# A change to a kernel

A Trainium2 kernel in Tile for eight cores. Each change is traced through the code before it is run; then its result is given, and at the end why.

## The inputs

From the reference program:

~~~python
kernel_name = 'mk_prb_d1_jaxref_r8_49486a'
~~~

The reference program's inputs, by name, type and shape, before any split over the cores:

~~~text
L0_attn_hidden_states: bfloat16 [2, 1024, 512]
L0_attn_up_w: bfloat16 [128, 512]
L0_attn_gate_w: bfloat16 [128, 512]
L0_attn_local_point: bfloat16 [128]
L0_attn_local_approx_output: bfloat16 [512, 128]
L0_attn_fuse_weight: bfloat16 [512, 128, 6]
L0_attn_discount_factor: bfloat16 [6]
L0_attn_ffn_gate_w: bfloat16 [1248, 512]
L0_attn_ffn_up_w: bfloat16 [1248, 512]
L0_attn_ffn_down_w: bfloat16 [512, 1248]
L0_ffn_w_gate: bfloat16 [1376, 512]
L0_ffn_w_up: bfloat16 [1376, 512]
L0_ffn_w_down: bfloat16 [512, 1376]
L0_ffn_s_gate: bfloat16 [1]
L0_ffn_s_up: bfloat16 [1]
L0_ffn_s_down: bfloat16 [1]
~~~

## The kernel

This version passes the check below.

~~~python
import math
from contextlib import ExitStack
import concourse.bass as bass
import concourse.masks as masks
from concourse import mybir
from concourse.libnrt import PhysicalAddress, get_dma_mask_from_physical, logical_to_physical_core_id
AX = ("core_a", "core_b", "hbm")
BF = mybir.dt.bfloat16
F32 = mybir.dt.float32
I16 = mybir.dt.int16
A = mybir.AluOpType
ACTF = mybir.ActivationFunctionType
XAX = mybir.AxisListType.X
ET = mybir.EngineType
H = 512
KT = 4
F1 = 1248
F2 = 1376
CH = 344
S7 = math.sqrt(7.0)
EPS = 1e-5
GROUP = [list(range(8))]
def input_shard_spec():
    return {"L0_attn_hidden_states": (None, AX, None)}
def kernel(tc, ins, outs):
    nc = tc.nc
    out = outs[0]
    x_d = ins["L0_attn_hidden_states"]
    V, S, G, P = nc.vector, nc.scalar, nc.gpsimd, nc.tensor
    def after(later, earlier):
        tc.add_manual_dep(
            later.ins, earlier.ins.name,
            mybir.DependencyInfo(mybir.DependencyClass.Sync, mybir.DependencyReason.DATA),
            reason="order",
        )
    with ExitStack() as es:
        wp = es.enter_context(tc.sbuf_pool(name="wp", bufs=1))
        sp = es.enter_context(tc.sbuf_pool(name="sp", bufs=1))
        rot = es.enter_context(tc.sbuf_pool(name="rot", bufs=3))
        tip = es.enter_context(tc.sbuf_pool(name="tip", bufs=4))
        work = es.enter_context(tc.psum_pool(name="work", bufs=4))
        accp = es.enter_context(tc.psum_pool(name="accp", bufs=2))
        d2p = es.enter_context(tc.psum_pool(name="d2p", bufs=2))
        es.enter_context(tc.manual_schedule(engines={ET.PE, ET.Activation, ET.DVE, ET.SP, ET.Pool}))
        def wt(shape, dt, name):
            return wp.tile(shape, dt, name=name)
        def st(shape, name, dt=F32):
            return sp.tile(shape, dt, name=name)
        SH = F2 * H // 8
        SHF = SH // 128
        xb = wt([128, 2, H], BF, "xb")
        shard = wt([128, 3, SHF], BF, "shard")
        gnat = wt([128, H], BF, "gnat")
        unat = wt([128, H], BF, "unat")
        lnat = wt([128, 4, 128], BF, "lnat")
        fnat = wt([128, 4, 768], BF, "fnat")
        for t in range(2):
            nc.sync.dma_start(out=xb[:, t, :], in_=x_d[t, :, :])
        nc.sync.dma_start(out=gnat[:], in_=ins["L0_attn_gate_w"][:, :])
        def load_shard(eng, pid, i, k):
            eng.dma_start(
                out=shard[:, i, :],
                in_=ins[k][:, :].flatten()[bass.ds(pid * SH, SH)].rearrange("(p f) -> p f", p=128),
            )
        pid_a = S.partition_id()
        pid_s = nc.sync.partition_id()
        load_shard(nc.scalar, pid_a, 0, "L0_ffn_w_gate")
        load_shard(nc.scalar, pid_a, 1, "L0_ffn_w_up")
        load_shard(nc.sync, pid_s, 2, "L0_ffn_w_down")
        nc.sync.dma_start(out=unat[:], in_=ins["L0_attn_up_w"][:, :])
        nc.sync.dma_start(
            out=lnat[:], in_=ins["L0_attn_local_approx_output"].rearrange("(p a) s -> p a s", a=4)
        )
        f_src = ins["L0_attn_fuse_weight"].rearrange("(h p a) s g -> h p a (s g)", h=2, a=2)
        nc.sync.dma_start(out=fnat[:, 0:2, :], in_=f_src[0])
        wz = wt([128, 512], BF, "wz")
        V.memset(wz[:].bitcast(F32), 0.0)
        ones = st([128, 128], "ones")
        V.memset(ones[:], 1.0)
        tb = st([128, 2], "tb")
        S.activation(tb[:, 0:1], ones[:, 0:1], ACTF.Silu)
        ident = st([128, 128], "ident", BF)
        masks.make_identity(nc, ident[:])
        mhalf = st([128, 2], "mhalf")
        G.memset(mhalf[:], -0.5)
        ecst = st([128, 6], "ecst")
        G.memset(ecst[:], math.e)
        lp = st([128, 1], "lp", BF)
        disc = st([128, 6], "disc", BF)
        G.dma_start(out=disc[:], in_=ins["L0_attn_discount_factor"][:].partition_broadcast(128))
        G.dma_start(out=lp[:], in_=ins["L0_attn_local_point"].rearrange("(p o) -> p o", o=1))
        sc3 = st([128, 3], "sc3", BF)
        for i, k in enumerate(("L0_ffn_s_gate", "L0_ffn_s_up", "L0_ffn_s_down")):
            G.dma_start(out=sc3[:, i : i + 1], in_=ins[k][:].partition_broadcast(128))
        warm = work.tile([128, 512], F32, name="warm", tag="w")
        for i in range(10):
            P.matmul(warm[:], lhsT=wz[:, 0:128], rhs=wz[:], start=True, stop=True)
        allp = st([128, 8, 5], "allp")
        with tc.collective(replica_groups=GROUP, shared_outs=[allp[:]], sems=1) as cc:
            stt = st([128, 2, 6], "stt")
            mv = st([128, 2, 2], "mv")
            ve = st([128, 2], "ve")
            rstd = st([128, 2], "rstd")
            rm = st([128, 6], "rm")
            cm = st([128, 6], "cm")
            lpf = st([128, 1], "lpf")
            junk = wt([128, H], BF, "junk")
            junk2 = wt([128, SHF], BF, "junk2")
            part = st([128, 5], "part")
            sa = st([128, 2], "sa")
            xn = wt([128, 2, H], BF, "xn")
            def abs_dev(t):
                S.activation(
                    junk[:], xb[:, t, :], ACTF.Abs, scale=-1.0, bias=mv[:, t, 0:1], accum_out=sa[:, t : t + 1]
                )
            for t in range(2):
                V.bn_stats(out=stt[:, t, :], in_=xb[:, t, :])
                V.bn_aggr(out=mv[:, t, :], in_=stt[:, t, :])
            V.tensor_scalar(rm[:, 0:1], disc[:, 0:1], -1.0, None, A.mult)
            V.tensor_scalar(ve[:], mv[:, :, 1], EPS, None, A.add)
            V.tensor_tensor(rm[:, 1:6], disc[:, 0:5], disc[:, 1:6], A.subtract)
            V.tensor_copy(lpf[:], lp[:])
            G.tensor_tensor(rstd[:], ve[:], mhalf[:], A.pow)
            C0, C1 = 500, 240
            abs_dev(0)
            S.activation(junk2[:, 0:C0], shard[:, 0, 0:C0], ACTF.Abs, accum_out=part[:, 0:1])
            S.activation(junk2[:, 0:C1], shard[:, 1, 0:C1], ACTF.Abs, accum_out=part[:, 1:2])
            S.activation(junk2[:], shard[:, 2, :], ACTF.Abs, accum_out=part[:, 2:3])
            V.tensor_reduce(part[:, 3:4], shard[:, 0, C0:SHF], XAX, A.add, apply_absolute_value=True)
            V.tensor_reduce(part[:, 4:5], shard[:, 1, C1:SHF], XAX, A.add, apply_absolute_value=True)
            for t in range(2):
                done = V.tensor_scalar(
                    xn[:, t, :], xb[:, t, :], mv[:, t, 0:1], rstd[:, t : t + 1], A.subtract, A.mult
                )
            after(nc.sync.dma_start(out=fnat[:, 2:4, :], in_=f_src[1]), done)
            cc.remote_dma_broadcast_einops(allp[:], part[:], remote_sem=cc.sems[0], repeat="R p f -> S p R f")
            cc.wait_inc(cc.sems[0], 16, acquire=[allp[:]])
        G.tensor_tensor(cm[:], ecst[:], rm[:], A.pow)
        def ptile():
            return work.tile([128, KT, 128], BF, name="pt", tag="w")
        xnT = wt([128, KT, 256], BF, "xnT")
        gtT = wt([128, KT, 128], BF, "gtT")
        upT = wt([128, KT, 128], BF, "upT")
        fT = wt([128, 6, H], BF, "fT")
        laoT = wt([128, H], BF, "laoT")
        fv = fnat[:].rearrange("p a (s g) -> p a g s", g=6)
        def lao_tr():
            pt = ptile()
            for a in range(4):
                P.transpose(pt[:, a, :], lnat[:, a, :], ident[:])
            S.copy(laoT[:].rearrange("s (p a) -> s a p", a=4), pt[:])
        def fuse_tr(h, g):
            pt = ptile()
            for i in range(4):
                P.transpose(pt[:, i, :], fv[:, 2 * h + i % 2, g + i // 2, :], ident[:])
            S.copy(
                fT[:, g : g + 2, 256 * h : 256 * h + 256].rearrange("s g (p a) -> s g a p", a=2),
                pt[:].rearrange("s (g a) p -> s g a p", a=2),
            )
        def gu_tr(src, dst, eng):
            pt = ptile()
            for k in range(KT):
                P.transpose(pt[:, k, :], src[:, 128 * k : 128 * k + 128], ident[:])
            eng(dst[:], pt[:])
        gu_tr(gnat, gtT, S.copy)
        abs_dev(1)
        for t in range(2):
            pt = ptile()
            for k in range(KT):
                P.transpose(pt[:, k, :], xn[:, t, 128 * k : 128 * k + 128], ident[:])
            V.tensor_copy(xnT[:, :, 128 * t : 128 * t + 128], pt[:])
        gu_tr(unat, upT, V.tensor_copy)
        ga = work.tile([128, 256], F32, name="ga", tag="w")
        ua = work.tile([128, 256], F32, name="ua", tag="w")
        for k in range(KT):
            P.matmul(ga[:], lhsT=gtT[:, k, :], rhs=xnT[:, k, :], start=k == 0, stop=k == KT - 1)
        for k in range(KT):
            P.matmul(ua[:], lhsT=upT[:, k, :], rhs=xnT[:, k, :], start=k == 0, stop=k == KT - 1)
        beta = st([128, 2], "beta")
        qsx = st([128, 2], "qsx")
        tot = st([128, 5], "tot")
        dl = wt([128, 256], F32, "dl")
        V.scalar_tensor_tensor(beta[:], sa[:], 1.0 / H, rstd[:], A.mult, A.mult)
        V.tensor_scalar(dl[:], ga[:], lpf[:], None, A.subtract)
        V.tensor_scalar(qsx[:], beta[:], EPS, None, A.add)
        V.reciprocal(qsx[:], qsx[:])
        f1g = wt([128, KT, F1], BF, "f1g")
        f1u = wt([128, KT, F1], BF, "f1u")
        f1d = wt([128, 10, H], BF, "f1d")
        f2g = wt([128, KT, F2], BF, "f2g")
        f2u = wt([128, KT, F2], BF, "f2u")
        f2d = wt([128, 11, H], BF, "f2d")
        qb = wt([128, 2, 1408], BF, "qb")
        qT = wt([128, 2, 11, 128], BF, "qT")
        T = nc.sync.dma_start_transpose
        for a, b in ((0, 688), (688, 1376)):
            for w, k in ((f2g, "L0_ffn_w_gate"), (f2u, "L0_ffn_w_up")):
                T(out=w[:, :, a:b], in_=ins[k][a:b, :])
        for a, b in ((0, 640), (640, 1248)):
            for w, k in ((f1g, "L0_attn_ffn_gate_w"), (f1u, "L0_attn_ffn_up_w")):
                T(out=w[:, :, a:b], in_=ins[k][a:b, :])
        T(out=f2d[:, 0:5, :], in_=ins["L0_ffn_w_down"][:, 0:640])
        T(out=f2d[:, 5:11, :], in_=ins["L0_ffn_w_down"][:, 608:F2])
        dk = wt([128, 256], F32, "dk")
        tm = wt([128, 7, 256], BF, "tm")
        xqi = wt([128, 2, H], I16, "xqi")
        xq = wt([128, 2, H], BF, "xq")
        xqT = wt([128, KT, 256], BF, "xqT")
        wm = st([128, 3], "wm")
        rs = st([128, 3], "rs")
        gcuc = st([128, 2, 2], "gcuc")
        gc, uc = gcuc[:, 0, :], gcuc[:, 1, :]
        auc = st([128, 2], "auc")
        def power(m):
            V.scalar_tensor_tensor(
                tm[:, m + 1, :], tm[:, m, :], cm[:, m : m + 1], (dk if m == 4 else dl)[:], A.mult, A.mult
            )
        S.copy(tm[:, 0, :], ua[:])
        lao_tr()
        V.scalar_tensor_tensor(qsx[:], qsx[:], S7, rstd[:], A.mult, A.mult)
        for t in range(2):
            G.tensor_scalar(xqi[:, t, :], xb[:, t, :], mv[:, t, 0:1], qsx[:, t : t + 1], A.subtract, A.mult)
        power(0)
        V.scalar_tensor_tensor(dk[:], dl[:], -2.5, dl[:], A.is_ge, A.mult)
        power(1)
        V.scalar_tensor_tensor(dk[:], dl[:], 2.5, dk[:], A.is_le, A.mult)
        power(2)
        for g in (0, 2, 4):
            fuse_tr(0, g)
        acc = [accp.tile([128, H], F32, name="acc%d" % t, tag="acc") for t in range(2)]
        def attn(g, lo=0, hi=512):
            for t in range(2):
                w = laoT[:, lo:hi] if g == 0 else fT[:, g - 1, lo:hi]
                P.matmul(acc[t][:, lo:hi], lhsT=tm[:, g, 128 * t : 128 * t + 128], rhs=w, start=g == 0, stop=g == 6)
        attn(0)
        attn(1, 0, 256)
        psw = work.tile([128, 40], F32, name="psw", tag="w")
        P.matmul(psw[:], lhsT=ones[:], rhs=allp[:].rearrange("p r c -> p (r c)"), start=True, stop=True)
        V.tensor_reduce(tot[:], psw[:].rearrange("p (r c) -> p c r", c=5), XAX, A.add)
        power(3)
        V.tensor_scalar(xq[:, 0, :], xqi[:, 0, :], -8.0, 7.0, A.max, A.min)
        V.tensor_tensor(tot[:, 0:2], tot[:, 0:2], tot[:, 3:5], A.add)
        power(4)
        V.tensor_scalar(wm[:], tot[:, 0:3], 1.0 / (F2 * H), None, A.mult)
        power(5)
        V.tensor_scalar(rs[:], wm[:], EPS, None, A.add)
        V.reciprocal(rs[:], rs[:])
        G.tensor_tensor(wm[:], wm[:], sc3[:], A.mult)
        G.tensor_scalar(gc, beta[:], wm[:, 0:1], None, A.mult)
        G.tensor_scalar(uc, beta[:], wm[:, 1:2], None, A.mult)
        d2 = [d2p.tile([128, H], F32, name="d2_0", tag="d2")]
        def ternA(w, i, act=False):
            n = w.shape[1] * w.shape[2]
            tmp = tip.tile([128, 1536], I16, name="ti")
            tv = tmp[:, 0:n].rearrange("p (a b) -> p a b", a=w.shape[1])
            if act:
                S.activation(tv, w, ACTF.Copy, scale=rs[:, i : i + 1])
            else:
                V.tensor_scalar(tv, w, rs[:, i : i + 1], None, A.mult)
            return tv
        def ternB(w, tv):
            V.tensor_scalar(w, tv, -1.0, 1.0, A.max, A.min)
        def tern2(w, i, c, act=(False, False)):
            ws = [w[:, :, CH * j : CH * j + CH] for j in (c, c + 1)]
            tv = [ternA(x, i, y) for x, y in zip(ws, act)]
            for x, y in zip(ws, tv):
                ternB(x, y)
        s2 = wt([128, 2, F2], F32, "s2")
        def f2mm(w, c, t):
            ps = work.tile([128, 512], F32, name="ps2", tag="w")
            for k in range(KT):
                P.matmul(
                    ps[:, 0:CH], lhsT=xqT[:, k, 128 * t : 128 * t + 128], rhs=w[:, k, CH * c : CH * c + CH],
                    start=k == 0, stop=k == KT - 1,
                )
            return ps
        def xq_tr(t):
            pt = ptile()
            for k in range(KT):
                P.transpose(pt[:, k, :], xq[:, t, 128 * k : 128 * k + 128], ident[:])
            S.copy(xqT[:, :, 128 * t : 128 * t + 128], pt[:])
        attn(2, 0, 256)
        fuse_tr(1, 0)
        attn(3, 0, 256)
        fuse_tr(1, 2)
        attn(1, 256, 512)
        attn(2, 256, 512)
        fuse_tr(1, 4)
        attn(4, 0, 256)
        attn(3, 256, 512)
        attn(4, 256, 512)
        xq_tr(0)
        for g in (5, 6):
            attn(g)
        rr = {}
        def gate_relu(c):
            for t in range(2):
                ps = f2mm(f2g, c, t)
                rr[c, t] = rot.tile([128, CH], F32, name="r2", bufs=6)
                S.activation(rr[c, t][:], ps[:, 0:CH], ACTF.Relu, scale=gc[:, t : t + 1])
        def gate_sq(c, pool=False):
            for t in range(2):
                dst, r = s2[:, t, CH * c : CH * c + CH], rr[c, t]
                if pool:
                    G.tensor_tensor(dst, r[:], r[:], A.mult)
                else:
                    S.activation(dst, r[:], ACTF.Square)
        G.memset(qb[:, :, 640:672], 0.0)
        oscl = st([128, 2], "oscl")
        mx = st([128, 2, 4], "mx")
        gam = st([128, 2], "gam")
        qs = st([128, 2], "qs")
        def up(c):
            cs = slice(CH * c, CH * c + CH)
            for t in range(2):
                ps = f2mm(f2u, c, t)
                V.tensor_tensor(s2[:, t, cs], ps[:, 0:CH], s2[:, t, cs], A.mult)
            for t in range(2):
                V.tensor_reduce(mx[:, t, c : c + 1], s2[:, t, cs], XAX, A.max, apply_absolute_value=True)
        g0, g1 = f2g[:, :, 0:CH], f2g[:, :, CH : 2 * CH]
        ti0 = ternA(g0, 0)
        V.tensor_scalar(xq[:, 1, :], xqi[:, 1, :], -8.0, 7.0, A.max, A.min)
        ternB(g0, ti0)
        ti1 = ternA(g1, 0)
        xq_tr(1)
        ternB(g1, ti1)
        gate_relu(0)
        gate_sq(0, pool=True)
        tern2(f2u, 1, 0)
        gate_relu(1)
        gate_sq(1)
        tern2(f2g, 0, 2)
        up(0)
        up(1)
        tern2(f2u, 1, 2, act=(True, True))
        gate_relu(2)
        gate_relu(3)
        gate_sq(2)
        gate_sq(3, pool=True)
        V.scalar_tensor_tensor(auc[:], uc, -1.0, uc, A.mult, A.max)
        up(2)
        up(3)
        V.tensor_reduce(gam[:], mx[:], XAX, A.max)
        V.tensor_tensor(gam[:], gam[:], auc[:], A.mult)
        V.tensor_scalar(qs[:], gam[:], EPS, None, A.add)
        V.reciprocal(qs[:], qs[:])
        V.scalar_tensor_tensor(qs[:], qs[:], 127.0, uc, A.mult, A.mult)
        V.tensor_scalar(oscl[:], gam[:], wm[:, 2:3], 1.0 / 127.0, A.mult, A.mult)
        qi = [rot.tile([128, F2], I16, name="qi") for t in range(2)]
        def quantA(t):
            V.tensor_scalar(qi[t][:], s2[:, t, :], qs[:, t : t + 1], None, A.mult)
        def quantB(t):
            V.tensor_scalar(qb[:, t, 0:640], qi[t][:, 0:640], -128.0, 127.0, A.max, A.min)
            V.tensor_scalar(qb[:, t, 672:1408], qi[t][:, 640:F2], -128.0, 127.0, A.max, A.min)
        accs = [wt([128, H], F32, "accs%d" % t) for t in range(2)]
        h1 = wt([128, 10, 256], BF, "h1")
        fd_src = ins["L0_attn_ffn_down_w"]
        for j in range(10):
            a = 128 * j if j < 5 else 128 * j - 32
            ps = work.tile([128, 512], F32, name="ps1", tag="w")
            for k in range(KT):
                P.matmul(ps[:, 0:256], lhsT=f1g[:, k, a : a + 128], rhs=xnT[:, k, :], start=k == 0, stop=k == KT - 1)
            for k in range(KT):
                P.matmul(ps[:, 256:512], lhsT=f1u[:, k, a : a + 128], rhs=xnT[:, k, :], start=k == 0, stop=k == KT - 1)
            sg = rot.tile([128, 256], F32, name="sg")
            S.activation(sg[:], ps[:, 0:256], ACTF.Silu)
            V.tensor_tensor(h1[:, j, :], ps[:, 256:512], sg[:], A.mult)
            if j == 0:
                quantA(0)
            if j == 1:
                quantB(0)
                S.activation(qi[1][:, 0:688], s2[:, 1, 0:688], ACTF.Copy, scale=qs[:, 1:2])
            if j == 2:
                S.activation(qi[1][:, 688:F2], s2[:, 1, 688:F2], ACTF.Copy, scale=qs[:, 1:2])
            if j == 3:
                quantB(1)
                T(out=qT[:, 0, :, :], in_=qb[:, 0, :])
                T(out=f1d[:, 0:5, :], in_=fd_src[:, 0:640])
                T(out=f1d[:, 5:10, :], in_=fd_src[:, 608:F1])
                T(out=qT[:, 1, :, :], in_=qb[:, 1, :])
            if j in (3, 4):
                V.tensor_tensor(accs[j - 3][:], acc[j - 3][:], xb[:, j - 3, :], A.add)
            if j == 5:
                V.memset(h1[0:32, 5, :], 0.0)
                pend = [ternA(f2d[:, 0:2, :], 2, act=True)]
            if j == 6:
                pend.append(ternA(f2d[:, 2:4, :], 2, act=True))
                ternB(f2d[:, 0:2, :], pend[0])
                pend.append(ternA(f2d[:, 4:5, :], 2))
                ternB(f2d[:, 4:5, :], pend[2])
            if j == 7:
                ternB(f2d[:, 2:4, :], pend[1])
                pend = [ternA(f2d[:, a:b, :], 2) for a, b in ((5, 8), (8, 11))]
                ternB(f2d[:, 5:8, :], pend[0])
            if j == 8:
                ternB(f2d[:, 8:11, :], pend[1])
        pieces = [(0, 0, 256), (0, 256, 512), (1, 0, 256), (1, 256, 512)]
        ev = []
        for i, (t, lo, hi) in enumerate(pieces):
            e = wt([128, 8, hi - lo], BF, "ev%d" % i)
            G.memset(e[:, 1:8, :].bitcast(F32), 0.0)
            ev.append(e)
        fin = [work.tile([128, 256], F32, name="fin%d" % i, tag="w") for i in range(4)]
        def f1down(i, j0, j1):
            t, lo, hi = pieces[i]
            for j in range(j0, j1):
                P.matmul(
                    fin[i][:], lhsT=h1[:, j, 128 * t : 128 * t + 128], rhs=f1d[:, j, lo:hi],
                    start=j == 0, stop=j == 9,
                )
        def ffn2down(dst, t, lo, hi):
            for j in range(11):
                P.matmul(dst, lhsT=qT[:, t, j, :], rhs=f2d[:, j, lo:hi], start=j == 0, stop=j == 10)
        with tc.collective(replica_groups=GROUP, shared_outs=[e[:, 1:8, :] for e in ev], sems=len(pieces)) as cc:
            def send(i):
                e, sem = ev[i], cc.sems[i]
                t, lo, hi = pieces[i]
                for arm in tc.SwitchCoreId([ET.Pool, ET.SP], n=128):
                    lg = int(arm.logical)
                    r = lg % 8
                    mine = arm.pa.phys
                    def phys(rank):
                        return logical_to_physical_core_id(lg - r + rank, arm.node_id_4, trn_type="TRN2")
                    if r != 0:
                        pa = PhysicalAddress.from_phys(phys(0), node_id=arm.node_id_4)
                        cc.remote_dma(
                            e[:, r, :], e[:, 0, :], remote_sem=sem, pid=pa.pnc, routing_id=pa.rid,
                            dma_engine_mask=get_dma_mask_from_physical(mine, phys(0)),
                        )
                    else:
                        nc.sync.dma_start(out=out[t, 0:128, lo:hi], in_=e[:, 0, :])
                        if i == 0:
                            cc.wait_entry_barrier(synchronizes=[x[:, 1:8, :] for x in ev])
                        n = sum(bin(get_dma_mask_from_physical(phys(k), mine)).count("1") for k in range(1, 8))
                        cc.wait_inc(sem, n, acquire=[e[:, 1:8, :]])
                        nc.sync.dma_start(
                            out=out[t, 128:1024, lo:hi].rearrange("(r p) f -> p r f", p=128), in_=e[:, 1:8, :]
                        )
            def combine(src, t, lo, hi):
                V.scalar_tensor_tensor(
                    accs[t][:, lo:hi], src, oscl[:, t : t + 1], accs[t][:, lo:hi], A.mult, A.add
                )
            def finish(i):
                t, lo, hi = pieces[i]
                V.tensor_tensor(ev[i][:, 0, :], fin[i][:], accs[t][:, lo:hi], A.add)
                send(i)
            ffn2down(d2[0][:], 0, 0, 512)
            combine(d2[0][:], 0, 0, 512)
            for i in range(3):
                f1down(i, 0, 5)
            for i in range(2):
                f1down(i, 5, 10)
                finish(i)
            for i in range(2, 4):
                t, lo, hi = pieces[i]
                if i == 3:
                    f1down(i, 0, 5)
                dh = accp.tile([128, 256], F32, name="dh%d" % i, tag="acc")
                ffn2down(dh[:], t, lo, hi)
                combine(dh[:], t, lo, hi)
                f1down(i, 5, 10)
                finish(i)
~~~

## The check

Each version is built for the chip and then run in the instruction-level simulator with its race detector on. The run must end, and the outputs must be finite and agree with the reference within bounds. A version can fail by a data race, a semaphore race, a deadlock, NaN or inf, wrong values, a read of memory that it has not written, or a refusal by the build. The simulator fills memory that was never written with NaN and refuses most reads of bytes that still belong to an earlier tile. Tile gives a tile its slot at its first write; tiles of one tag take their slots in the order in which the code first writes them, while other ready work may be reordered; a deadlock over slots is found when the kernel is built.

## Change 1, to the kernel above

~~~diff
--- before.py
+++ after.py
@@ -89,13 +89,25 @@
         disc = st([128, 6], "disc", BF)
         G.dma_start(out=disc[:], in_=ins["L0_attn_discount_factor"][:].partition_broadcast(128))
         G.dma_start(out=lp[:], in_=ins["L0_attn_local_point"].rearrange("(p o) -> p o", o=1))
-        sc3 = st([128, 3], "sc3", BF)
-        for i, k in enumerate(("L0_ffn_s_gate", "L0_ffn_s_up", "L0_ffn_s_down")):
-            G.dma_start(out=sc3[:, i : i + 1], in_=ins[k][:].partition_broadcast(128))
+        ones_b = st([128, 2], "ones_b", BF)
+        V.memset(ones_b[:], 1.0)
+        def ptile():
+            return work.tile([128, KT, 128], BF, name="pt", tag="w")
+        gtT = wt([128, KT, 128], BF, "gtT")
+        upT = wt([128, KT, 128], BF, "upT")
+        def gu_tr(src, dst, eng):
+            pt = ptile()
+            for k in range(KT):
+                P.transpose(pt[:, k, :], src[:, 128 * k : 128 * k + 128], ident[:])
+            eng(dst[:], pt[:])
         warm = work.tile([128, 512], F32, name="warm", tag="w")
-        for i in range(10):
-            P.matmul(warm[:], lhsT=wz[:, 0:128], rhs=wz[:], start=True, stop=True)
-        allp = st([128, 8, 5], "allp")
+        def warmup(n):
+            for _ in range(n):
+                P.matmul(warm[:], lhsT=wz[:, 0:128], rhs=wz[:], start=True, stop=True)
+        warmup(6)
+        gu_tr(gnat, gtT, S.copy)
+        warmup(2)
+        allp = st([128, 8, 3], "allp")
         with tc.collective(replica_groups=GROUP, shared_outs=[allp[:]], sems=1) as cc:
             stt = st([128, 2, 6], "stt")
             mv = st([128, 2, 2], "mv")
@@ -106,7 +118,9 @@
             lpf = st([128, 1], "lpf")
             junk = wt([128, H], BF, "junk")
             junk2 = wt([128, SHF], BF, "junk2")
-            part = st([128, 5], "part")
+            part = st([128, 3], "part")
+            absw = wt([128, 2, SHF], BF, "absw")
+            pss = d2p.tile([128, 2], F32, name="pss", tag="d2")
             sa = st([128, 2], "sa")
             xn = wt([128, 2, H], BF, "xn")
             def abs_dev(t):
@@ -115,32 +129,39 @@
                 )
             for t in range(2):
                 V.bn_stats(out=stt[:, t, :], in_=xb[:, t, :])
+            for t in range(2):
                 V.bn_aggr(out=mv[:, t, :], in_=stt[:, t, :])
             V.tensor_scalar(rm[:, 0:1], disc[:, 0:1], -1.0, None, A.mult)
             V.tensor_scalar(ve[:], mv[:, :, 1], EPS, None, A.add)
-            V.tensor_tensor(rm[:, 1:6], disc[:, 0:5], disc[:, 1:6], A.subtract)
-            V.tensor_copy(lpf[:], lp[:])
             G.tensor_tensor(rstd[:], ve[:], mhalf[:], A.pow)
-            C0, C1 = 500, 240
             abs_dev(0)
-            S.activation(junk2[:, 0:C0], shard[:, 0, 0:C0], ACTF.Abs, accum_out=part[:, 0:1])
-            S.activation(junk2[:, 0:C1], shard[:, 1, 0:C1], ACTF.Abs, accum_out=part[:, 1:2])
             S.activation(junk2[:], shard[:, 2, :], ACTF.Abs, accum_out=part[:, 2:3])
-            V.tensor_reduce(part[:, 3:4], shard[:, 0, C0:SHF], XAX, A.add, apply_absolute_value=True)
-            V.tensor_reduce(part[:, 4:5], shard[:, 1, C1:SHF], XAX, A.add, apply_absolute_value=True)
+            abs_dev(1)
+            for i in range(2):
+                V.tensor_scalar(absw[:, i, :].bitcast(I16), shard[:, i, :].bitcast(I16), 0x7FFF, None, A.bitwise_and)
+                if i == 0:
+                    V.tensor_tensor(rm[:, 1:6], disc[:, 0:5], disc[:, 1:6], A.subtract)
+                    V.tensor_copy(lpf[:], lp[:])
+                for c in (0, 640, 128, 256, 384, 512):
+                    n = min(128, SHF - c)
+                    P.matmul(
+                        pss[0:n, i : i + 1], lhsT=absw[:, i, c : c + n], rhs=ones_b[:, 0:1],
+                        start=c == 0, stop=c == 512,
+                    )
             for t in range(2):
                 done = V.tensor_scalar(
                     xn[:, t, :], xb[:, t, :], mv[:, t, 0:1], rstd[:, t : t + 1], A.subtract, A.mult
                 )
+                if t == 0:
+                    V.tensor_copy(part[:, 0:2], pss[:])
             after(nc.sync.dma_start(out=fnat[:, 2:4, :], in_=f_src[1]), done)
             cc.remote_dma_broadcast_einops(allp[:], part[:], remote_sem=cc.sems[0], repeat="R p f -> S p R f")
             cc.wait_inc(cc.sems[0], 16, acquire=[allp[:]])
         G.tensor_tensor(cm[:], ecst[:], rm[:], A.pow)
-        def ptile():
-            return work.tile([128, KT, 128], BF, name="pt", tag="w")
+        sc3 = st([128, 3], "sc3", BF)
+        for i, k in enumerate(("L0_ffn_s_gate", "L0_ffn_s_up", "L0_ffn_s_down")):
+            G.dma_start(out=sc3[:, i : i + 1], in_=ins[k][:].partition_broadcast(128))
         xnT = wt([128, KT, 256], BF, "xnT")
-        gtT = wt([128, KT, 128], BF, "gtT")
-        upT = wt([128, KT, 128], BF, "upT")
         fT = wt([128, 6, H], BF, "fT")
         laoT = wt([128, H], BF, "laoT")
         fv = fnat[:].rearrange("p a (s g) -> p a g s", g=6)
@@ -157,19 +178,13 @@
                 fT[:, g : g + 2, 256 * h : 256 * h + 256].rearrange("s g (p a) -> s g a p", a=2),
                 pt[:].rearrange("s (g a) p -> s g a p", a=2),
             )
-        def gu_tr(src, dst, eng):
-            pt = ptile()
-            for k in range(KT):
-                P.transpose(pt[:, k, :], src[:, 128 * k : 128 * k + 128], ident[:])
-            eng(dst[:], pt[:])
-        gu_tr(gnat, gtT, S.copy)
-        abs_dev(1)
         for t in range(2):
             pt = ptile()
             for k in range(KT):
                 P.transpose(pt[:, k, :], xn[:, t, 128 * k : 128 * k + 128], ident[:])
             V.tensor_copy(xnT[:, :, 128 * t : 128 * t + 128], pt[:])
-        gu_tr(unat, upT, V.tensor_copy)
+        gu_tr(unat, upT, S.copy)
+        lao_tr()
         ga = work.tile([128, 256], F32, name="ga", tag="w")
         ua = work.tile([128, 256], F32, name="ua", tag="w")
         for k in range(KT):
@@ -178,7 +193,7 @@
             P.matmul(ua[:], lhsT=upT[:, k, :], rhs=xnT[:, k, :], start=k == 0, stop=k == KT - 1)
         beta = st([128, 2], "beta")
         qsx = st([128, 2], "qsx")
-        tot = st([128, 5], "tot")
+        tot = st([128, 3], "tot")
         dl = wt([128, 256], F32, "dl")
         V.scalar_tensor_tensor(beta[:], sa[:], 1.0 / H, rstd[:], A.mult, A.mult)
         V.tensor_scalar(dl[:], ga[:], lpf[:], None, A.subtract)
@@ -196,11 +211,10 @@
         for a, b in ((0, 688), (688, 1376)):
             for w, k in ((f2g, "L0_ffn_w_gate"), (f2u, "L0_ffn_w_up")):
                 T(out=w[:, :, a:b], in_=ins[k][a:b, :])
+        T(out=f1g[:], in_=ins["L0_attn_ffn_gate_w"][:, :])
         for a, b in ((0, 640), (640, 1248)):
-            for w, k in ((f1g, "L0_attn_ffn_gate_w"), (f1u, "L0_attn_ffn_up_w")):
-                T(out=w[:, :, a:b], in_=ins[k][a:b, :])
-        T(out=f2d[:, 0:5, :], in_=ins["L0_ffn_w_down"][:, 0:640])
-        T(out=f2d[:, 5:11, :], in_=ins["L0_ffn_w_down"][:, 608:F2])
+            T(out=f1u[:, :, a:b], in_=ins["L0_attn_ffn_up_w"][a:b, :])
+        T(out=f1d[:, 0:5, :], in_=ins["L0_attn_ffn_down_w"][:, 0:640])
         dk = wt([128, 256], F32, "dk")
         tm = wt([128, 7, 256], BF, "tm")
         xqi = wt([128, 2, H], I16, "xqi")
@@ -216,17 +230,19 @@
                 tm[:, m + 1, :], tm[:, m, :], cm[:, m : m + 1], (dk if m == 4 else dl)[:], A.mult, A.mult
             )
         S.copy(tm[:, 0, :], ua[:])
-        lao_tr()
         V.scalar_tensor_tensor(qsx[:], qsx[:], S7, rstd[:], A.mult, A.mult)
-        for t in range(2):
-            G.tensor_scalar(xqi[:, t, :], xb[:, t, :], mv[:, t, 0:1], qsx[:, t : t + 1], A.subtract, A.mult)
+        def xq_int(eng, t):
+            eng.tensor_scalar(xqi[:, t, :], xb[:, t, :], mv[:, t, 0:1], qsx[:, t : t + 1], A.subtract, A.mult)
+        keep = wt([128, 256], F32, "keep")
+        xq_int(G, 0)
         power(0)
-        V.scalar_tensor_tensor(dk[:], dl[:], -2.5, dl[:], A.is_ge, A.mult)
         power(1)
-        V.scalar_tensor_tensor(dk[:], dl[:], 2.5, dk[:], A.is_le, A.mult)
         power(2)
-        for g in (0, 2, 4):
-            fuse_tr(0, g)
+        V.scalar_tensor_tensor(dk[:], keep[:], 2.5, dl[:], A.is_le, A.mult)
+        fuse_tr(0, 0)
+        S.activation(keep[:], dl[:], ACTF.Abs)
+        fuse_tr(0, 2)
+        fuse_tr(0, 4)
         acc = [accp.tile([128, H], F32, name="acc%d" % t, tag="acc") for t in range(2)]
         def attn(g, lo=0, hi=512):
             for t in range(2):
@@ -234,17 +250,18 @@
                 P.matmul(acc[t][:, lo:hi], lhsT=tm[:, g, 128 * t : 128 * t + 128], rhs=w, start=g == 0, stop=g == 6)
         attn(0)
         attn(1, 0, 256)
-        psw = work.tile([128, 40], F32, name="psw", tag="w")
+        psw = work.tile([128, 24], F32, name="psw", tag="w")
         P.matmul(psw[:], lhsT=ones[:], rhs=allp[:].rearrange("p r c -> p (r c)"), start=True, stop=True)
-        V.tensor_reduce(tot[:], psw[:].rearrange("p (r c) -> p c r", c=5), XAX, A.add)
+        V.tensor_reduce(tot[:], psw[:].rearrange("p (r c) -> p c r", c=3), XAX, A.add)
         power(3)
+        V.tensor_scalar(wm[:], tot[:], 1.0 / (F2 * H), None, A.mult)
+        power(4)
+        V.tensor_scalar(rs[:], wm[:], EPS, None, A.add)
+        power(5)
+        V.reciprocal(rs[:], rs[:])
+        xq_int(V, 1)
         V.tensor_scalar(xq[:, 0, :], xqi[:, 0, :], -8.0, 7.0, A.max, A.min)
-        V.tensor_tensor(tot[:, 0:2], tot[:, 0:2], tot[:, 3:5], A.add)
-        power(4)
-        V.tensor_scalar(wm[:], tot[:, 0:3], 1.0 / (F2 * H), None, A.mult)
-        power(5)
-        V.tensor_scalar(rs[:], wm[:], EPS, None, A.add)
-        V.reciprocal(rs[:], rs[:])
+        V.tensor_scalar(xq[:, 1, :], xqi[:, 1, :], -8.0, 7.0, A.max, A.min)
         G.tensor_tensor(wm[:], wm[:], sc3[:], A.mult)
         G.tensor_scalar(gc, beta[:], wm[:, 0:1], None, A.mult)
         G.tensor_scalar(uc, beta[:], wm[:, 1:2], None, A.mult)
@@ -319,7 +336,6 @@
                 V.tensor_reduce(mx[:, t, c : c + 1], s2[:, t, cs], XAX, A.max, apply_absolute_value=True)
         g0, g1 = f2g[:, :, 0:CH], f2g[:, :, CH : 2 * CH]
         ti0 = ternA(g0, 0)
-        V.tensor_scalar(xq[:, 1, :], xqi[:, 1, :], -8.0, 7.0, A.max, A.min)
         ternB(g0, ti0)
         ti1 = ternA(g1, 0)
         xq_tr(1)
@@ -354,14 +370,27 @@
             V.tensor_scalar(qb[:, t, 672:1408], qi[t][:, 640:F2], -128.0, 127.0, A.max, A.min)
         accs = [wt([128, H], F32, "accs%d" % t) for t in range(2)]
         h1 = wt([128, 10, 256], BF, "h1")
-        fd_src = ins["L0_attn_ffn_down_w"]
+        ps1 = {}
+        def f1mm(j, half):
+            a = 128 * j if j < 5 else 128 * j - 32
+            if half == 0:
+                pool, tag = (d2p, "d2") if j == 3 else (work, "w")
+                ps1[j] = pool.tile([128, 512], F32, name="ps1", tag=tag)
+            w = (f1g, f1u)[half]
+            for k in range(KT):
+                P.matmul(
+                    ps1[j][:, 256 * half : 256 * half + 256], lhsT=w[:, k, a : a + 128], rhs=xnT[:, k, :],
+                    start=k == 0, stop=k == KT - 1,
+                )
+        for j in range(3):
+            f1mm(j, 0)
         for j in range(10):
-            a = 128 * j if j < 5 else 128 * j - 32
-            ps = work.tile([128, 512], F32, name="ps1", tag="w")
-            for k in range(KT):
-                P.matmul(ps[:, 0:256], lhsT=f1g[:, k, a : a + 128], rhs=xnT[:, k, :], start=k == 0, stop=k == KT - 1)
-            for k in range(KT):
-                P.matmul(ps[:, 256:512], lhsT=f1u[:, k, a : a + 128], rhs=xnT[:, k, :], start=k == 0, stop=k == KT - 1)
+            if j == 0:
+                f1mm(3, 0)
+            elif 4 <= j + 2 < 10:
+                f1mm(j + 2, 0)
+            f1mm(j, 1)
+            ps = ps1[j]
             sg = rot.tile([128, 256], F32, name="sg")
             S.activation(sg[:], ps[:, 0:256], ACTF.Silu)
             V.tensor_tensor(h1[:, j, :], ps[:, 256:512], sg[:], A.mult)
@@ -375,25 +404,14 @@
             if j == 3:
                 quantB(1)
                 T(out=qT[:, 0, :, :], in_=qb[:, 0, :])
-                T(out=f1d[:, 0:5, :], in_=fd_src[:, 0:640])
-                T(out=f1d[:, 5:10, :], in_=fd_src[:, 608:F1])
+                T(out=f2d[:, 0:5, :], in_=ins["L0_ffn_w_down"][:, 0:640])
                 T(out=qT[:, 1, :, :], in_=qb[:, 1, :])
+                T(out=f2d[:, 5:11, :], in_=ins["L0_ffn_w_down"][:, 608:F2])
+                T(out=f1d[:, 5:10, :], in_=ins["L0_attn_ffn_down_w"][:, 608:F1])
             if j in (3, 4):
                 V.tensor_tensor(accs[j - 3][:], acc[j - 3][:], xb[:, j - 3, :], A.add)
             if j == 5:
                 V.memset(h1[0:32, 5, :], 0.0)
-                pend = [ternA(f2d[:, 0:2, :], 2, act=True)]
-            if j == 6:
-                pend.append(ternA(f2d[:, 2:4, :], 2, act=True))
-                ternB(f2d[:, 0:2, :], pend[0])
-                pend.append(ternA(f2d[:, 4:5, :], 2))
-                ternB(f2d[:, 4:5, :], pend[2])
-            if j == 7:
-                ternB(f2d[:, 2:4, :], pend[1])
-                pend = [ternA(f2d[:, a:b, :], 2) for a, b in ((5, 8), (8, 11))]
-                ternB(f2d[:, 5:8, :], pend[0])
-            if j == 8:
-                ternB(f2d[:, 8:11, :], pend[1])
         pieces = [(0, 0, 256), (0, 256, 512), (1, 0, 256), (1, 256, 512)]
         ev = []
         for i, (t, lo, hi) in enumerate(pieces):
@@ -408,8 +426,8 @@
                     fin[i][:], lhsT=h1[:, j, 128 * t : 128 * t + 128], rhs=f1d[:, j, lo:hi],
                     start=j == 0, stop=j == 9,
                 )
-        def ffn2down(dst, t, lo, hi):
-            for j in range(11):
+        def ffn2down(dst, t, lo, hi, j0=0, j1=11):
+            for j in range(j0, j1):
                 P.matmul(dst, lhsT=qT[:, t, j, :], rhs=f2d[:, j, lo:hi], start=j == 0, stop=j == 10)
         with tc.collective(replica_groups=GROUP, shared_outs=[e[:, 1:8, :] for e in ev], sems=len(pieces)) as cc:
             def send(i):
@@ -444,19 +462,28 @@
                 t, lo, hi = pieces[i]
                 V.tensor_tensor(ev[i][:, 0, :], fin[i][:], accs[t][:, lo:hi], A.add)
                 send(i)
-            ffn2down(d2[0][:], 0, 0, 512)
+            dh = {i: accp.tile([128, 256], F32, name="dh%d" % i, tag="acc") for i in (2, 3)}
+            def f2tern(a, b, act=False):
+                return f2d[:, a:b, :], ternA(f2d[:, a:b, :], 2, act=act)
+            q0, q1, q2 = f2tern(0, 2, True), f2tern(2, 3), f2tern(3, 5)
+            for q in (q1, q0, q2):
+                ternB(*q)
+            for i in range(4):
+                f1down(i, 0, 5)
+            ffn2down(d2[0][:], 0, 0, 512, 0, 5)
+            for i in (2, 3):
+                ffn2down(dh[i][:], 1, pieces[i][1], pieces[i][2], 0, 5)
+            q0, q1, q2 = f2tern(5, 7, True), f2tern(7, 9), f2tern(9, 11)
+            for q in (q1, q0, q2):
+                ternB(*q)
+            ffn2down(d2[0][:], 0, 0, 512, 5, 11)
             combine(d2[0][:], 0, 0, 512)
-            for i in range(3):
-                f1down(i, 0, 5)
             for i in range(2):
                 f1down(i, 5, 10)
                 finish(i)
             for i in range(2, 4):
                 t, lo, hi = pieces[i]
-                if i == 3:
-                    f1down(i, 0, 5)
-                dh = accp.tile([128, 256], F32, name="dh%d" % i, tag="acc")
-                ffn2down(dh[:], t, lo, hi)
-                combine(dh[:], t, lo, hi)
+                ffn2down(dh[i][:], t, lo, hi, 5, 11)
+                combine(dh[i][:], t, lo, hi)
                 f1down(i, 5, 10)
                 finish(i)
~~~

### Trace

1. The diff in order.
- sc3's three loads move below the first collective. `ones_b` (SBUF bf16 [128,2]) is new. `ptile`, `gtT`, `upT` and `gu_tr` move up. `warm` gets 6+2 matmuls with `gu_tr(gnat, ...)` between. `allp` becomes [128,8,3].
- `part` becomes [128,3]. `absw` (bf16 [128,2,688]) and `pss` (PSUM, tag "d2") are new.
- Absolute sums of shards 0 and 1 move to a bitwise mask plus matmuls. `abs_dev(1)` moves up.
- `lao_tr()` moves before `ga`. `unat`'s evacuation moves to ScalarE.
- Transposing loads are reordered: f1g whole, f1d's first half early, f2d later.
- `keep` (F32 [128,256]) is new, and the `dk` code, `xq_int` and wm/rs chain change.
- `ps1` is split into halves, with one tile in tag "d2".
- The f2d ternary work, `f1down`, `ffn2down` and `dh` are rearranged in the second collective.

2. The `sc3` move. Its reader is `G.tensor_tensor(wm[:], wm[:], sc3[:], A.mult)`, much later. The three DMAs write columns 0, 1 and 2 before that line in the code, so Tile draws the dependency. Closed by code order.

3. Work slots (4) at the start. `warm` takes the first, the gnat pt the second, the two xn pts the third and fourth. The unat pt takes `warm`'s slot. Is `warm` still in use? Its last access is `warmup(2)`, before the collective, so its release precedes. The lao pt then follows the gnat pt, which `S.copy` has read; ga and ua follow the xn pts, read by `V.tensor_copy`. None of these releases depends on a later tile.

4. The mask: `absw[:, i, :].bitcast(I16)` from `shard[:, i, :].bitcast(I16)` with 0x7FFF. Both sides are 2-byte, and clearing the sign bit of bf16 gives its absolute value; the Trainium skill's page on DVE scalar operands says bit-vector mode passes raw bits. SHF = 1376·512/8/128 = 688.

5. The pss matmuls: c = 0 (n 128, start), 640 (n 48), 128, 256, 384, 512 (stop). The widths sum to 5·128+48 = 688. Does the 48-column matmul harm rows 48 to 127? It is not a start and writes only rows 0 to 47; the other rows already hold c=0's sums with bits set. For i=1, start at c=0 clears the bank's bits while column 0 is already complete; the skill's PSUM page says bits are cleared, not data. Column 0 survives, and column 1 accumulates over its own bits. Every row of both columns is written before `V.tensor_copy(part[:, 0:2], pss[:])`. `part[:, 2:3]` comes from ScalarE's accumulator. All three columns have a writer.

6. The totals: `psw` is [128,24] = 8·3, reduced with c=3 to `tot` [128,3]. Summing pss over partitions gives the whole shard sum, so the old add of columns 3 and 4 is rightly gone. The divisor F2·H is unchanged.

7. The `dk` code. The lines in order are:
`power(2)`
`V.scalar_tensor_tensor(dk[:], keep[:], 2.5, dl[:], A.is_le, A.mult)`
`fuse_tr(0, 0)`
`S.activation(keep[:], dl[:], ACTF.Abs)`
Who writes `keep` before the VectorE line reads it? `keep = wt([128, 256], F32, "keep")` only creates the tile. Between it and the read stand `xq_int(G, 0)`, `power(0)`, `power(1)` and `power(2)`; these write xqi and tm only. A search of the other printed lines finds no other writer than the ScalarE line, which follows the read.

8. Could scheduling put the ScalarE write first? Tile builds its dependencies from the code's order. The read comes first, so the pair becomes write-after-read: the activation is held behind the VectorE read, not the other way. No manual dependency connects them; `after` is called only for fnat. The read therefore meets bytes of `keep` that no instruction has written, on every schedule. `wp` has bufs=1 and `keep` is its own tag, so no earlier tile of that name supplies values either. The intended values, |dl| compared with 2.5, exist only afterwards and are never read again, since `dk` is not rewritten.

9. What follows if the read were let through: memory never written is NaN. NaN is_le 2.5 would give a false comparison and a zero `dk`, feeding `power(4)`. That would be wrong values later on, but the read itself is earlier.

10. Remaining places. The "d2" tag has 2 slots: pss first, `ps1[3]` second, and `d2[0]`, first written in the last collective, third, after pss was read. f1mm on "w": ps1[0], [1], [2] take three, ps1[4] at j=2 the fourth, and ps1[5] at j=3 reuses ps1[0]'s slot, whose Silu and multiply stand at j=0. The last trips allocate 8 and 9 at j=6 and 7 over tiles already consumed. The group in half 0 finishes before half 1 starts in the same bank, so its sums stand.

11. `dh` uses "acc" slots after acc[0] and acc[1] are read at j=3 and 4. fin's four banks follow ps1[6] to ps1[9]. Halves 0..5 and 5..11 keep one start at j=0 and one stop at j=10, and each of the five interleaved groups has its own bank. f2tern covers f2d rows 0 to 5 and 5 to 11 completely; three tip tiles are live at once out of four, at most 2·512 = 1024 of 1536 elements each.

12. The reordered T loads all stay on the SP queue, one transposing stream. Both halves of f1d, f2d and qT are loaded before their readers in the code. f1u covers 0:640 and 640:1248, f1g all 1248. These close.

13. Forecast. The only fault found is the read of `keep` before its single writer, certain on every schedule because the dependency runs from the read to the write. The simulator is expected to stop at that VectorE instruction, as a read of never-written memory. A builder objection to a tile read before its first write is a lesser possibility, which the printed lines do not show.

Verdict before the run: it reads memory that it has not written, or goes out of bounds (chance of passing: 3 in 100).

### Result

The version read memory that it had not written, or went out of bounds.

~~~text
concourse.bass_interp.WorkerFailure: Worker process crashed during simulation: 3 (exit code 1), 4 (exit code 1), 7 (exit code 1), 8 (exit code 1)
Worker 3 raised RuntimeError: Attempt to read data for sbuf tensor keep_301 (id: 62) accessed memory that's uninitialized
(The other workers' errors are in this exception's `raised`, and on stderr.)
~~~

## Trying a fix

Step 7 found it: `keep_301` in the message is the [128, 256] tile `keep`, read by the `dk` line before the `ACTF.Abs` activation, its only writer. The repair puts that write before the read; `dl` is already complete there, and `power(4)` still comes later.

~~~diff
--- before.py
+++ after.py
@@ -239,7 +239,7 @@
         power(1)
         power(2)
+        S.activation(keep[:], dl[:], ACTF.Abs)
         V.scalar_tensor_tensor(dk[:], keep[:], 2.5, dl[:], A.is_le, A.mult)
         fuse_tr(0, 0)
-        S.activation(keep[:], dl[:], ACTF.Abs)
         fuse_tr(0, 2)
         fuse_tr(0, 4)
~~~

With the activation first, the dependency becomes read-after-write, and `dk` holds `dl` where its absolute value is at most 2.5, as the two old comparisons gave. No tile or byte is added. ScalarE waits only for `dl`, which needs nothing from the moved lines, so no cycle arises. The remaining risk is a fault further on that the early stop hid, in the rearranged PSUM groups or the second collective; recounting their slots found none. Chance of passing: 90 in 100.

The patched version passed the check.

The run confirms that the patched version passes the whole check; it was not run on a chip. The patch cures the fault: the activation now supplies the bytes that the comparison reads. The wait it adds, VectorE on ScalarE, is needed. The `S.copy` of `fuse_tr(0, 0)` now stands behind the activation on ScalarE; no part of the change is given up. The printed code shows no other place to mend.

## Why change 1 failed

Tile derives dependencies from code order, so a read that stands above the tile's only write becomes a write after a read, and waiting cannot supply the bytes. The rule comes from Tile's tracking; the message names the tensor but not the instruction.

On a chip (not run) the order would be the same: the mask in `dk`, which feeds `power(4)`, would be taken from leftover SBUF bytes, so the result would be harmed. In the passing kernel the mask came from `dl` itself, and `dk` was written by its -2.5 line before the 2.5 line read it.

The trace in hindsight. The forecast was right. Steps 7 and 8 decided it. Step 11 is false in "each of the five interleaved groups has its own bank": four `fin` tiles, `d2[0]` and two `dh` tiles make seven open groups, in seven banks; the conclusion of separate banks stands. The failing run settles the doubt in step 13 about a builder objection: the build accepted the kernel and the simulation stopped. Step 9's zero `dk` is a guess about a comparison with NaN that no run shows. No second fault was named, and the pass of the patched version shows none behind the first.

To carry over. When a change adds a tile, or moves a tile's producer or consumer among other lines, check that a write of the bytes that each read takes stands above that read in code order, since Tile turns the reverse order into a write after a read.
